# A change to a kernel

A Trainium2 kernel in raw Bass. Each change is traced through the code before it is run; then its result is given, and at the end why.

## The inputs

From the reference program:

~~~python
kernel_name = 'mk_xattn_seq_d4_seqx_r8_864a49'
~~~

The reference program's inputs, by name, type and shape:

~~~text
x: float32 [64, 64, 256]
ctx_1024: float32 [64, 64, 128]
pos_1xS: int32 [1, 64]
mask_BxS_ik0: int32 [64, 64]
mask_BxS2_bk0: bool [64, 64]
L0_xattn_W_mem: float32 [256, 128]
L0_xattn_W_gate: float32 [256, 512]
L0_xattn_b_gate: float32 [256]
L0_xattn_norm_w: float32 [256]
L1_xattn_ln_in_w: float32 [256]
L1_xattn_ln_post_attn_w: float32 [256]
L1_xattn_ln_post_cross_w: float32 [256]
L1_xattn_v_qkv: float32 [256, 768]
L1_xattn_l_qkv: float32 [256, 768]
L1_xattn_v_dense: float32 [256, 256]
L1_xattn_l_dense: float32 [256, 256]
L1_xattn_cq_w: float32 [256, 128]
L1_xattn_ckv_w: float32 [128, 256]
L1_xattn_cdense_w: float32 [128, 256]
L1_xattn_v_gate: float32 [256, 688]
L1_xattn_v_up: float32 [256, 688]
L1_xattn_v_down: float32 [688, 256]
L1_xattn_l_gate: float32 [256, 688]
L1_xattn_l_up: float32 [256, 688]
L1_xattn_l_down: float32 [688, 256]
L2_xattn_ln_q_g: float32 [256]
L2_xattn_ln_q_b: float32 [256]
L2_xattn_Wq: float32 [256, 1024]
L2_xattn_Wkv: float32 [128, 2048]
L2_xattn_Wo: float32 [1024, 256]
L2_xattn_attn_gate: float32 [1]
L2_xattn_ln_ff_g: float32 [256]
L2_xattn_ln_ff_b: float32 [256]
L2_xattn_W1: float32 [256, 1024]
L2_xattn_W2: float32 [1024, 256]
L2_xattn_ff_gate: float32 [1]
L3_xattn_ln_in_w: float32 [256]
L3_xattn_ln_post_attn_w: float32 [256]
L3_xattn_ln_post_cross_w: float32 [256]
L3_xattn_v_qkv: float32 [256, 768]
L3_xattn_l_qkv: float32 [256, 768]
L3_xattn_v_dense: float32 [256, 256]
L3_xattn_l_dense: float32 [256, 256]
L3_xattn_cq_w: float32 [256, 128]
L3_xattn_ckv_w: float32 [128, 256]
L3_xattn_cdense_w: float32 [128, 256]
L3_xattn_v_gate: float32 [256, 688]
L3_xattn_v_up: float32 [256, 688]
L3_xattn_v_down: float32 [688, 256]
L3_xattn_l_gate: float32 [256, 688]
L3_xattn_l_up: float32 [256, 688]
L3_xattn_l_down: float32 [688, 256]
~~~

## The kernel

This version passes the check below. Parts that the changes do not touch are left out, as marked.

~~~python
import numpy as np
import concourse.bass as bass
from concourse import mybir
from contextlib import ExitStack
F32 = mybir.dt.float32
F32R = mybir.dt.float32r
BF16 = mybir.dt.bfloat16
I32 = mybir.dt.int32
U8 = mybir.dt.uint8
ALU = mybir.AluOpType
ACT = mybir.ActivationFunctionType
AX = mybir.AxisListType
P = 128
B, S, D = 64, 64, 256
DC = 128
PAIRS = B // 2
CH = D // P
NH = 16
HD = D // NH
# ... lines 20 to 22 left out
J = NH // 2
I = 688
IC = -(-I // P)
FF = 4 * D
G = 4
GROUPS = PAIRS // G
GT = G * P
MASKED = -1.0e38
FIRST, LAST = 3, 26
TOK = B * S
# ... lines 33 to 40 left out
def constants():
# ... lines 42 to 48 left out
    inv = np.float32(1) / np.float32(10000) ** (np.arange(0, HD, 2, dtype=np.float32) / np.float32(HD))
# ... lines 50 to 61 left out
class Count:
    def __init__(self, handle, per=1):
        self.handle, self.per, self.base = handle, per, 0
    def at(self, units, extra=0):
        return units * self.per + (self.base + extra)
    def due(self, units, extra=0):
        return not isinstance(units, int) or units * self.per + extra > 0
    def close(self, units):
        self.base += self.per * units
def build(nc, t):
    with ExitStack() as ctx:
        def sb(name, shape, dt=F32, where=None):
            return (where or ctx).enter_context(nc.sbuf_tensor(name, shape, dt))
        def ps(name, cols=512):
            return ctx.enter_context(nc.psum_tensor(name, [P, cols], F32))
        def count(name, per=1):
            return Count(ctx.enter_context(nc.semaphore(name)), per)
        x_res = sb("x_res", [P, NT * D])
        ctx_all = sb("ctx_all", [P, TOK])
# ... lines 81 to 88 left out
        x_back = nc.dram_tensor("x_back", (TOK, D), F32, kind="Internal").ap()
        home_d = nc.dram_tensor("home_d", (NT * P, 1), I32, kind="Internal").ap()
        const = sb("const", [P, C_KEEP])
        ident_b = sb("ident_b", [P, P], BF16)
        causal_b = sb("causal_b", [P, S], BF16)
        block_b = sb("block_b", [P, P], BF16)
        keymask = sb("keymask", [P, PAIRS, S], BF16)
        rope = sb("rope", [P, 2 * HD])
        vm = sb("vm", [P, PAIRS, 2])
        half_neg = sb("half_neg", [P, G])
        eps6 = sb("eps6", [P, G])
        eps5 = sb("eps5", [P, G])
        stat = sb("stat", [P, 2, G])
        rstd = sb("rstd", [P, 2, G])
        km_raw = sb("km_raw", [P, PAIRS, S], U8)
        ident = const[:, C_IDENT:C_IDENT + P]
        pool_w = sb("pool_w", [P, 10 * 1024])
        def view(buf, at, *shape):
            v = buf[:, at:at + int(np.prod(shape))]
# ... lines 108 to 114 stand in the diff
        w_gated = (view(pool_w, 0, 2 * CH, 2, I), view(pool_w, 3 * CH * INNER, 2, IC, D), sb("f_w_ln", [P, CH]))
        w_latent = (view(pool_w, 0, CH, INNER), view(pool_w, CH * INNER, 2 * INNER), view(pool_w, 2 * CH * INNER, J, D),
                    sb("a2_ln", [P, 2, CH]), sb("a2_gate", [P, 2]))
        w_gelu = (view(pool_w, 3 * CH * INNER, CH, FF), view(pool_w, 3 * CH * INNER + CH * FF, FF // P, D), sb("f2_ln", [P, 2, CH]),
                  sb("f2_gate", [P, 2]))
        ps_all = ps("ps_all", 4096)
        ps_t, ps_a, ps_b = (ps_all[:, 512 * k:512 * k + 512] for k in range(3))
        ps_s = ps_all[:, 1536:2560]
        ps_p, ps_o, ps_d = (ps_all[:, 512 * k:512 * k + 512] for k in range(5, 8))
        ps_gu = ps_all[:, 512:512 + GU]
        ps_h = ps_all[:, 2048:2048 + IC * P]
# ... lines 126 to 132 stand in the diff
        aggr_ok = count("aggr_ok")
        eps_ok = count("eps_ok")
        rstd_ok = count("rstd_ok")
        mixw_ok = count("mixw_ok")
        xn_ok = count("xn_ok")
        xt_pe = count("xt_pe")
        xt_ok = count("xt_ok")
        qk_pe = count("qk_pe")
        rope1 = count("rope1")
        rope_ok = count("rope_ok")
        qkt_pe = count("qkt_pe")
        qkt_ok = count("qkt_ok")
        kx_ok = count("kx_ok")
        v_pe = count("v_pe")
        v_ok = count("v_ok")
        s_pe = count("s_pe", 2)
        max_ok = count("max_ok", 2)
        sub_ok = count("sub_ok", 2)
        exp_ok = count("exp_ok", 2)
        sum_ok = count("sum_ok", 2)
        inv_ok = count("inv_ok")
        prob_ok = count("prob_ok")
        pt_pe = count("pt_pe", 2)
        pt_ok = count("pt_ok", 2)
        pv_pe = count("pv_pe", 2)
        o_ok = count("o_ok", 2)
        d_pe = count("d_pe")
        sel_ok = count("sel_ok")
# ... lines 161 to 163 left out
        g_pe = count("g_pe")
# ... lines 165 to 174 left out
        ctx_ok = count("ctx_ok")
        wq_ok = count("wq_ok")
# ... lines 177 to 182 left out
        mix_ok = count("mix_ok")
        res_ok = count("res_ok")
        fill_ok = count("fill_ok", 16)
        home_put = count("home_put", 16)
        home_in = count("home_in", 16)
        sorted_put = count("sorted_put", 16)
        tile_in = [count(f"tile_in{u}", 32) for u in range(2)]
        back_put = count("back_put", 16)
        back_in = [count(f"back_in{u}", 16) for u in range(2)]
        gu_pe = count("gu_pe", 2)
# ... lines 193 to 200 stand in the diff
        def previous_done(eng):
            if res_ok.base > 0:
                eng.wait_ge(res_ok.handle, res_ok.at(0))
        def x_tile(p):
            return x_res[:, bass.ds(p * D, D)]
        def has_group2(g):
            return g < PAIRS // 2
        def k_units(p, b):
            return 4 * (p // 2 + 1) + 2 * (p % 2) + b + 1
        def steps(eng, step):
            for p in range(FIRST):
                step(p, p % 2)
            with eng.Fori(0, (LAST - FIRST + 1) // 2) as i:
                for u in range(2):
                    step(2 * i + (FIRST + u), (FIRST + u) % 2)
            for p in range(LAST + 1, PAIRS + 1):
                step(p, p % 2)
# ... lines 218 to 225 stand in the diff
            eng.dma_start(w_norm[:], t["L0_xattn_norm_w"].rearrange("(a n) -> a n", a=1).broadcast_to([P, D])) \
                .then_inc(sem, 16)
        def load_self(eng, sem, n):
            w_qkv, w_out, w_ln = w_self
            for e, x in enumerate("vl"):
                eng.dma_start(w_qkv[:, e * CH:e * CH + CH],
                              t[f"L{n}_xattn_{x}_qkv"].rearrange("(c p) n -> p c n", p=P)).then_inc(sem, 16)
                eng.dma_start(w_out[:, :, e], t[f"L{n}_xattn_{x}_dense"].rearrange("(c p) n -> p c n", p=P)) \
                    .then_inc(sem, 16)
            eng.dma_start(w_ln[:], t[f"L{n}_xattn_ln_in_w"]).then_inc(sem, 16)
        def load_cross(eng, sem, n):
            w_q, w_kv, w_out, w_ln = w_cross
            eng.dma_start(w_q[:], t[f"L{n}_xattn_cq_w"].rearrange("(c p) n -> p c n", p=P)).then_inc(sem, 16)
            eng.dma_start(w_kv[:], t[f"L{n}_xattn_ckv_w"]).then_inc(sem, 16)
            eng.dma_start(w_out[:], t[f"L{n}_xattn_cdense_w"]).then_inc(sem, 16)
            eng.dma_start(w_ln[:], t[f"L{n}_xattn_ln_post_cross_w"]).then_inc(sem, 16)
        def load_gated(eng, sem, n):
            w_in, w_down, w_ln = w_gated
            full = I // P * P
            for e, x in enumerate("vl"):
                for r, y in enumerate(("gate", "up")):
                    eng.dma_start(w_in[:, e * CH:e * CH + CH, r],
                                  t[f"L{n}_xattn_{x}_{y}"].rearrange("(c p) n -> p c n", p=P)).then_inc(sem, 16)
                down = t[f"L{n}_xattn_{x}_down"]
                eng.dma_start(w_down[:, e, 0:IC - 1], down[0:full, :].rearrange("(c p) n -> p c n", p=P)) \
                    .then_inc(sem, 16)
                eng.dma_start(w_down[0:I - full, e, IC - 1], down[full:I, :]).then_inc(sem, 16)
            eng.dma_start(w_ln[:], t[f"L{n}_xattn_ln_post_attn_w"]).then_inc(sem, 16)
        def load_latent(eng, sem):
            w_q, w_kv, w_out, ln, gate = w_latent
# ... lines 256 to 265 left out
        def load_gelu(eng, sem):
            w_in, w_out, ln, gate = w_gelu
# ... lines 268 to 414 left out
        def softmax_front(dve, mx, probs, p, u):
            s3 = ps_s[:].rearrange("p (h k) -> p h k", k=S)
            pr = probs[:, u].rearrange("p (h k) -> p h k", k=S)
# ... lines 418 to 428 left out
        def softmax_exp(act, probs, p, u, scale):
            for r in range(2):
                act.wait_ge(sub_ok.handle, sub_ok.at(p, r + 1))
                cols = slice(J * S * r, J * S * (r + 1))
# ... lines 433 to 442 left out
        def softmax_norm(pool, sm, probs, p, u):
            pool.wait_ge(inv_ok.handle, inv_ok.at(p + 1))
            pr = probs[:, u].rearrange("p (h k) -> p h k", k=S)
            nc.gpsimd.tensor_tensor(pr, pr, sm[:, u, 1].unsqueeze(2).broadcast_to([P, NH, S]), ALU.mult) \
                .then_inc(prob_ok.handle, 1)
        def prob_transposes(pe, probs, p, u):
            pe.wait_ge(prob_ok.handle, prob_ok.at(p + 1))
            for r, bank in enumerate((ps_p, ps_d)):
                if r == 0:
                    if pt_ok.due(p):
                        pe.wait_ge(pt_ok.handle, pt_ok.at(p))
                    if o_ok.due(p):
                        pe.wait_ge(o_ok.handle, o_ok.at(p))
                else:
                    if res_ok.due(p):
                        pe.wait_ge(res_ok.handle, res_ok.at(p))
                for j in range(4):
                    ins = nc.tensor.transpose(bank[:, j * P:j * P + P],
                                              probs[:, u, (4 * r + j) * P:(4 * r + j + 1) * P], ident)
                ins.then_inc(pt_pe.handle, 1)
        def prob_copies(act, pt, p):
            for r, bank in enumerate((ps_p, ps_d)):
                act.wait_ge(pt_pe.handle, pt_pe.at(p, r + 1))
                if r == 0:
                    if pv_pe.due(p):
                        act.wait_ge(pv_pe.handle, pv_pe.at(p))
                nc.scalar.activation(pt[:, 4 * r:4 * r + 4].rearrange("p j q -> p (j q)"), bank[:], ACT.Copy) \
# ... lines 470 to 722 stand in the diff
                        pool.indirect_dma_start(home_d, bass.IndirectOffsetOnAxis(slot_i[:, p:p + 1], 0),
# ... lines 724 to 750 stand in the diff
                    return sb(f"s{n}_{name}", shape, dt, own)
                w_qkv, w_out, w_ln = w_self
                HV = HD + 1
                VS = 3
                junk = ob("junk", [P, D])
                power = ob("power", [P, PAIRS])
                factor = ob("factor", [P, PAIRS])
# ... lines 758 to 770 left out
                mx = ob("mx", [P, 2, NH])
                inv = ob("inv", [P, 2, J])
                probs = ob("probs", [P, 2, NH * S])
                pt = ob("pt", [P, J, P])
# ... lines 775 to 792 left out
                def _(pe):
                    previous_done(pe)
                    def xt_(p):
# ... lines 796 to 838 left out
                    def scores(p):
# ... lines 840 to 965 left out
                    def pt_copy(p):
                        for r, bank in enumerate((ps_p, ps_d)):
                            act.wait_ge(pt_pe.handle, pt_pe.at(p, r + 1))
                            if r == 0 and pv_pe.due(p):
                                act.wait_ge(pv_pe.handle, pv_pe.at(p))
                            nc.scalar.activation(pt[:, 4 * r:4 * r + 4].rearrange("p j q -> p (j q)"), bank,
                                                 ACT.Copy).then_inc(pt_ok.handle, 1)
# ... lines 973 to 1142 left out
                def ob(name, shape, dt=F32):
                    return sb(f"c{n}_{name}", shape, dt, own)
# ... lines 1145 to 1175 left out
                    def xt_(p):
                        if xt_ok.due(p):
                            pe.wait_ge(xt_ok.handle, xt_ok.at(p))
                        for c in range(CH):
                            ins = nc.tensor.transpose(ps_t[:, c * P:c * P + P],
                                                      x_res[:, p * D + c * P:p * D + c * P + P], ident)
                        ins.then_inc(xt_pe.handle, 1)
# ... lines 1183 to 1280 left out
                    def xt_copy(p):
                        act.wait_ge(xt_pe.handle, xt_pe.at(p + 1))
                        if qk_pe.due(p - 1):
                            act.wait_ge(qk_pe.handle, qk_pe.at(p - 1))
                        nc.scalar.activation(xt[:, p % 2], ps_t[:, 0:CH * P], ACT.Copy).then_inc(xt_ok.handle, 1)
# ... lines 1286 to 1293 left out
                    def pt_copy(p):
                        for r, bank in enumerate((ps_p, ps_d)):
                            act.wait_ge(pt_pe.handle, pt_pe.at(p, r + 1))
                            if r == 0 and pv_pe.due(p):
                                act.wait_ge(pv_pe.handle, pv_pe.at(p))
                            nc.scalar.activation(pt[:, 4 * r:4 * r + 4].rearrange("p j q -> p (j q)"), bank,
                                                 ACT.Copy).then_inc(pt_ok.handle, 1)
# ... lines 1301 to 1436 left out
                def ob(name, shape, dt=F32):
                    return sb(f"a2_{name}", shape, dt, own)
# ... lines 1439 to 1650 left out
                    def v_copy(p):
                        act.wait_ge(v2_pe.handle, v2_pe.at(p, 1))
                        if pv_pe.due(p - 1):
                            act.wait_ge(pv_pe.handle, pv_pe.at(p - 1))
                        nc.scalar.activation(vb[p % 2][0][:], ps_a[:], ACT.Copy).then_inc(v_half.handle, 1)
# ... lines 1656 to 1699 left out
                    def rstd_(g):
                        pool.wait_ge(stat_ok.handle, stat_ok.at(2 * g + 2))
                        nc.gpsimd.tensor_tensor(var[:], mv[:, :, 1], eps5[:, 0:2], ALU.add).then_inc(eps_ok.handle, 1)
                        pool.wait_ge(eps_ok.handle, eps_ok.at(g + 1))
                        if xn_ok.due(2 * g):
                            pool.wait_ge(xn_ok.handle, xn_ok.at(2 * g))
                        nc.gpsimd.tensor_tensor(inv_std[:], var[:], half_neg[:, 0:2], ALU.pow).then_inc(rstd_ok.handle, 1)
# ... lines 1707 to 1747 left out
                    def v_copy(p):
                        dve.wait_ge(v2_pe.handle, v2_pe.at(p + 1))
                        if pv_pe.due(p - 1):
                            dve.wait_ge(pv_pe.handle, pv_pe.at(p - 1))
                        nc.vector.tensor_copy(vb[p % 2][1][:], ps_b[:]).then_inc(v_ok.handle, 1)
# ... lines 1753 to 1841 left out
        def gated_feed_forward(n, loaded, load_next, store=False):
            with ExitStack() as own:
                def ob(name, shape, dt=F32):
                    return sb(f"f{n}_{name}", shape, dt, own)
# ... lines 1846 to 2073 left out
        def gelu_feed_forward(loaded, load_next):
            M = FF // P
            with ExitStack() as own:
                def ob(name, shape, dt=F32):
                    return sb(f"f2_{name}", shape, dt, own)
# ... lines 2079 to 2141 left out
                    def step(g):
                        up(g)
                        down(g)
# ... lines 2145 to 2182 left out
                def _(pool):
                    previous_done(pool)
                    def rstd_(g):
                        pool.wait_ge(stat_ok.handle, stat_ok.at(g * G + G))
                        nc.gpsimd.tensor_tensor(stat[:, 1], mv[:, :, 1], eps5[:], ALU.add).then_inc(eps_ok.handle, 1)
                        pool.wait_ge(eps_ok.handle, eps_ok.at(g + 1))
                        if xn_ok.due(g * G):
                            pool.wait_ge(xn_ok.handle, xn_ok.at(g * G))
                        nc.gpsimd.tensor_tensor(rstd[:, 0], stat[:, 1], half_neg[:], ALU.pow).then_inc(rstd_ok.handle, 1)
                    def step(g):
                        if has_group(g + 1):
                            rstd_(g + 1)
# ... lines 2195 to 2197 left out
                def _(dve):
# ... lines 2199 to 2225 left out
                    def step(g):
# ... lines 2227 to 2258 left out
        def out_rows(g):
            return t["out"].rearrange("(n two) s d -> (two s) n d", two=2)[:, bass.ds(g * G, G), :]
        phases = [(layer0, None),
                  (lambda *w: self_attention(1, *w), lambda eng, sem: load_self(eng, sem, 1)),
                  (lambda *w: cross_attention(1, *w), lambda eng, sem: load_cross(eng, sem, 1)),
                  (lambda *w: gated_feed_forward(1, *w), lambda eng, sem: load_gated(eng, sem, 1)),
                  (latent_attention, load_latent),
                  (gelu_feed_forward, load_gelu),
                  (lambda *w: self_attention(3, *w), lambda eng, sem: load_self(eng, sem, 3)),
                  (lambda *w: cross_attention(3, *w), lambda eng, sem: load_cross(eng, sem, 3)),
                  (lambda *w: gated_feed_forward(3, *w, store=True), lambda eng, sem: load_gated(eng, sem, 3))]
        with nc.Block() as block:
            for k, (phase, _) in enumerate(phases):
# ... lines 2272 to 2278 left out
        "cdense_w", "v_gate", "v_up", "v_down", "l_gate", "l_up", "l_down"],
    2: ["ln_q_g", "ln_q_b", "Wq", "Wkv", "Wo", "attn_gate", "ln_ff_g", "ln_ff_b", "W1", "W2", "ff_gate"],
}
_WEIGHTS[3] = _WEIGHTS[1]
def kernel(**inputs):
    import concourse.bacc as bacc
# ... lines 2285 to 2291 stand in the diff
            a = np.asarray(inputs[f"L{n}_xattn_{w}"])
            host[f"L{n}_xattn_{w}"] = a.reshape(CH, P).T if w.startswith("ln_") else a
    host["consts"] = constants()
    nc = bacc.Bacc("TRN2", target_bir_lowering=False, num_devices=1)
    arrays, t = {}, {}
    for name, a in host.items():
        arrays[f"in_{name}"] = np.ascontiguousarray(a)
        t[name] = nc.dram_tensor(f"in_{name}", a.shape, mybir.dt.from_np(a.dtype), kind="ExternalInput").ap()
# ... lines 2300 to 2303 left out
~~~

## The check

Each version is built for the chip and then run in the instruction-level simulator with its race detector on. The run must end, and the outputs must be finite and agree with the reference within bounds. A version can fail by a data race, a semaphore race, a deadlock, NaN or inf, wrong values, a read of memory that it has not written, or a refusal by the build. The simulator fills memory that was never written with NaN and refuses most reads of bytes that still belong to an earlier tile. The race detector takes semaphore waits and drains, with what follows from them, as order. Queue order serves between TensorE's matmuls and transposes, except in the row-tile case below; on another engine it does not order a compute instruction's write after an earlier compute instruction's read, whatever the distance. It also counts as data races, when nothing orders them, two engines on one PSUM bank and 32-partition quadrant, reads included; two matmuls from different row tiles of one tiling mode into one bank and quadrant; and two Pool instructions in which different Q7 cores both read or both write the same 16 partitions, the cores being counted from each operand's start partition. A wait on an engine's compute instruction covers its earlier compute instructions. Most reads of SBUF or PSUM bytes last written under another tensor's name are refused, padding included.

## Change 1, to the kernel above

~~~diff
--- before.py
+++ after.py
@@ -108,7 +108,8 @@
             names = "abc"[:len(shape)]
             return v if len(shape) == 1 else v.rearrange(f"p ({' '.join(names)}) -> p {' '.join(names)}",
                                                          **dict(zip(names[1:], shape[1:])))
-        w_l0 = (view(pool_w, 0, D), view(pool_w, D, 2 * CH, D), view(pool_w, D + 2 * CH * D, D), view(pool_w, 2 * D + 2 * CH * D, D))
+        w_l0 = (view(pool_w, 0, D), view(pool_w, D, 2 * CH, D), view(pool_w, D + 2 * CH * D, D), view(pool_w, 2 * D + 2 * CH * D, D),
+                view(pool_w, 3 * D + 2 * CH * D, CH, DC))
         self_w = sb("self_w", [P, 2 * CH * 3 * D + CH * 2 * D])
         w_self = (view(self_w, 0, 2 * CH, 3 * D), view(self_w, 2 * CH * 3 * D, CH, 2, D), sb("s_w_ln", [P, CH]))
         w_cross = (sb("c_w_q", [P, CH, DC]), sb("c_w_kv", [P, 2 * DC]), sb("c_w_out", [P, D]), sb("c_w_ln", [P, CH]))
@@ -126,7 +127,9 @@
         shapes_in = count("shapes_in", 16)
         keymask_in = count("keymask_in", 16)
         weights_in = [count(f"weights_in{u}", 16) for u in range(2)]
-        ctx_in = [count(f"ctx_in{u}", 16) for u in range(2)]
+        rows_in_sem = [count(f"rows_in{u}", 16) for u in range(3)]
+        gx_pe, gx_ok, mc_ok, z_ok, th_ok, gated_ok = (
+            count(name) for name in ("gx_pe", "gx_ok", "mc_ok", "z_ok", "th_ok", "gated_ok"))
         stored = count("stored", 16)
         cold = count("cold")
         stat_ok = count("stat_ok")
@@ -193,8 +196,6 @@
         th_pe = count("th_pe")
         hpad_ok = count("hpad_ok")
         hlow_ok = count("hlow_ok")
-        def arrival(p, u, dmas):
-            return (p + (2 - u)) * (8 * dmas) + ctx_in[u].base
         def close(units, *used):
             for c in used:
                 c.close(units)
@@ -218,8 +219,9 @@
         def has(p):
             return not isinstance(p, int) or 0 <= p < PAIRS
         def load_l0(eng, sem):
-            w_mem, w_gate, bias, w_norm = w_l0
-            eng.dma_start(w_mem[:], t["W_mem_T"]).then_inc(sem, 16)
+            w_mem_t, w_gate, bias, w_norm, w_mem = w_l0
+            eng.dma_start(w_mem[:], t["W_mem"].rearrange("(c p) n -> p c n", p=P)).then_inc(sem, 16)
+            eng.dma_start(w_mem_t[:], t["W_mem_T"]).then_inc(sem, 16)
             eng.dma_start(w_gate[:], t["W_gate_T"].rearrange("(c p) n -> p c n", p=P)).then_inc(sem, 16)
             eng.dma_start(bias[:], t["L0_xattn_b_gate"].rearrange("(a n) -> a n", a=1).broadcast_to([P, D])) \
                 .then_inc(sem, 16)
@@ -470,253 +472,273 @@
                     .then_inc(pt_ok.handle, 1)
         def layer0(loaded, load_next):
             with ExitStack() as own:
-                w_mem, w_gate, bias, w_norm = w_l0
-                rows = sb("l0_rows", [P, 2, D + DC], F32, own)
-                xt = sb("l0_xt", [P, 2, 3 * P], F32, own)
-                mpt = sb("l0_mpt", [P, 2 * P], F32, own)
-                mp = sb("l0_mp", [P, 2, D], F32, own)
-                gx = sb("l0_gx", [P, PAIRS * D], F32, own)
-                mx = sb("l0_mx", [P, 2, 2], F32, own)
-                sm = sb("l0_sm", [P, 2, 2], F32, own)
-                pr = sb("l0_pr", [P, 2, 2, P], F32, own)
-                pt = sb("l0_pt", [P, P], F32, own)
-                mc = sb("l0_mc", [P, 2, D], F32, own)
-                mct = sb("l0_mct", [P, 2 * P], F32, own)
-                z = sb("l0_z", [P, 3, D], F32, own)
-                junk = sb("l0_junk", [P, D], F32, own)
+                def ob(name, shape, dt=F32):
+                    return sb(f"l0_{name}", shape, dt, own)
+                w_mem_t, w_gate, bias, w_norm, w_mem = w_l0
+                R, X, M, Z = 3, 3, 3, 3
+                rows = ob("rows", [P, R, D + DC])
+                xt = ob("xt", [P, X, 3 * P])
+                qt = ob("qt", [P, 2, P])
+                w_both = ob("w_both", [P, 2 * D])
+                both = ob("both", [P, M, 2 * D])
+                gx = ob("gx", [P, 4, D])
+                mx = ob("mx", [P, PAIRS])
+                neg = ob("neg", [P, PAIRS])
+                sm = ob("sm", [P, PAIRS])
+                inv = ob("inv", [P, PAIRS])
+                power = ob("power", [P, PAIRS])
+                shifted = ob("shifted", [P, PAIRS])
+                factor = ob("factor", [P, PAIRS])
+                pr = ob("pr", [P, 2, P])
+                pt = ob("pt", [P, 2, P])
+                mc = ob("mc", [P, 2, D])
+                z = ob("z", [P, 2, D])
+                th = ob("th", [P, 2, D])
+                gated = ob("gated", [P, D])
+                junk = ob("junk", [P, D])
                 SCALE = D ** -0.5
+                s_at = ps_s[:, 0:S]
+                out_banks = (ps_o, ps_s[:, 512:1024])
+                def col(buf, p):
+                    return buf[:, p:p + 1]
                 @block.sync
                 def _(sp):
                     previous_done(sp)
-                    def step(p, u):
-                        if has(p + 2):
-                            if xt_pe.due(p + 1):
-                                sp.wait_ge(xt_pe.handle, xt_pe.at(p + 1))
-                            sp.dma_start(rows[:, u, 0:D], x_flat[bass.ds((p + 2) * P, P), :]) \
-                                .then_inc(ctx_in[u].handle, 16)
-                            sp.dma_start(rows[:, u, D:D + DC], ctx_rows(p + 2)).then_inc(ctx_in[u].handle, 16)
-                            sp.dma_start(x_tile(p + 2), x_flat[bass.ds((p + 2) * P, P), :]) \
-                                .then_inc(ctx_in[u].handle, 16)
-                    for p in (-2, -1):
-                        step(p, p % 2)
+                    def load(p):
+                        if p >= R:
+                            sp.wait_ge(xt_pe.handle, xt_pe.at(p - R + 1))
+                        for to, rows_in in ((rows[:, p % R, 0:D], x_flat[p * P:p * P + P, :]),
+                                            (rows[:, p % R, D:D + DC], ctx_flat[p * P:p * P + P, :]),
+                                            (x_tile(p), x_flat[p * P:p * P + P, :])):
+                            sp.dma_start(to, rows_in).then_inc(rows_in_sem[p % R].handle, 16)
+                    for p in range(R):
+                        load(p)
                     km = t["mask_BxS2_bk0"].rearrange("(n two) k -> two n k", two=2)
                     for u in range(2):
                         sp.dma_start(km_raw[S * u:S * u + S], km[u:u + 1].broadcast_to([S, PAIRS, S])) \
                             .then_inc(keymask_in.handle, 16)
-                    steps(sp, step)
+                    for p in range(R, PAIRS):
+                        load(p)
                 @block.tensor
                 def _(pe):
                     previous_done(pe)
-                    pe.wait_ge(loaded.handle, loaded.at(0, 64))
-                    def xt_(p, u):
-                        pe.wait_ge(ctx_in[u].handle, arrival(p, u, 3))
+                    def xt_(p):
+                        pe.wait_ge(rows_in_sem[p % R].handle, rows_in_sem[p % R].at(3 * (p // R + 1)))
                         if xt_ok.due(p):
                             pe.wait_ge(xt_ok.handle, xt_ok.at(p))
                         for c in range(3):
-                            ins = nc.tensor.transpose(ps_t[:, c * P:c * P + P], rows[:, u, c * P:c * P + P], ident)
+                            ins = nc.tensor.transpose(ps_t[:, c * P:c * P + P], rows[:, p % R, c * P:c * P + P], ident)
                         ins.then_inc(xt_pe.handle, 1)
-                    def memory_t(p, u):
+                    def query(p):
                         pe.wait_ge(xt_ok.handle, xt_ok.at(p + 1))
                         if qkt_ok.due(p):
                             pe.wait_ge(qkt_ok.handle, qkt_ok.at(p))
                         for c in range(CH):
-                            ins = nc.tensor.matmul(ps_a[:, c * P:c * P + P], w_mem[:, c * P:c * P + P],
-                                                   xt[:, u, 2 * P:3 * P], start=True, stop=True)
+                            ins = nc.tensor.matmul(ps_a[:, 0:P], w_mem[:, c], xt[:, p % X, c * P:c * P + P],
+                                                   start=(c == 0), stop=(c == CH - 1))
                         ins.then_inc(qk_pe.handle, 1)
-                    def memory(p, u):
+                    def memory(p):
                         if v_ok.due(p):
                             pe.wait_ge(v_ok.handle, v_ok.at(p))
-                        nc.tensor.matmul(ps_b[:, 0:D], xt[:, u, 2 * P:3 * P], w_mem[:], start=True, stop=True)
+                        nc.tensor.matmul(ps_d[:], xt[:, p % X, 2 * P:3 * P], w_both[:], start=True, stop=True) \
+                            .then_inc(v_pe.handle, 1)
+                    def gate_x(p):
+                        if gx_ok.due(p):
+                            pe.wait_ge(gx_ok.handle, gx_ok.at(p))
                         for c in range(CH):
-                            ins = nc.tensor.matmul(ps_b[:, D:2 * D], xt[:, u, c * P:c * P + P], w_gate[:, c],
+                            ins = nc.tensor.matmul(ps_b[:, 0:D], xt[:, p % X, c * P:c * P + P], w_gate[:, c],
                                                    start=(c == 0), stop=(c == CH - 1))
-                        ins.then_inc(v_pe.handle, 1)
-                    def scores(p, u):
+                        ins.then_inc(gx_pe.handle, 1)
+                    def scores(p):
                         pe.wait_ge(qkt_ok.handle, qkt_ok.at(p + 1))
                         if exp_ok.due(p):
                             pe.wait_ge(exp_ok.handle, exp_ok.at(p))
-                        nc.tensor.matmul(ps_s[:, 0:P], ident_b[:], block_b[:], start=True, stop=False)
-                        for c in range(CH):
-                            ins = nc.tensor.matmul(ps_s[:, 0:P], xt[:, u, c * P:c * P + P], mpt[:, c * P:c * P + P],
-                                                   start=False, stop=(c == CH - 1))
+                        for b in range(2):
+                            cols = slice(S * b, S * b + S)
+                            ins = nc.tensor.matmul(s_at[cols], qt[:, p % 2, cols],
+                                                   xt[:, p % X, 2 * P + S * b:2 * P + S * b + S], start=True, stop=True)
                         ins.then_inc(s_pe.handle, 2)
-                    def probs_t(p, u):
-                        pe.wait_ge(prob_ok.handle, prob_ok.at(p + 1))
+                    def probs_t(p):
+                        pe.wait_ge(exp_ok.handle, exp_ok.at(p + 1))
                         if pt_ok.due(p):
                             pe.wait_ge(pt_ok.handle, pt_ok.at(p))
-                        nc.tensor.transpose(ps_p[:, 0:P], pr[:, u, 1], ident).then_inc(pt_pe.handle, 2)
-                    def context(p, u):
+                        nc.tensor.transpose(ps_p[:, 0:P], pr[:, p % 2], ident).then_inc(pt_pe.handle, 2)
+                    def context(p):
                         pe.wait_ge(pt_ok.handle, pt_ok.at(p + 1))
                         pe.wait_ge(v_ok.handle, v_ok.at(p + 1))
-                        if o_ok.due(p):
-                            pe.wait_ge(o_ok.handle, o_ok.at(p))
-                        nc.tensor.matmul(ps_o[:, 0:D], pt[:], mp[:, u], start=True, stop=True) \
-                            .then_inc(pv_pe.handle, 1)
-                    def context_t(p, u):
-                        pe.wait_ge(o_ok.handle, o_ok.at(p, 1))
-                        for c in range(CH):
-                            ins = nc.tensor.transpose(ps_o[:, D + c * P:D + c * P + P], mc[:, u, c * P:c * P + P], ident)
-                        ins.then_inc(pv_pe.handle, 1)
-                    def gate(p, u):
-                        pe.wait_ge(o_ok.handle, o_ok.at(p + 1))
-                        if sel_ok.due(p):
-                            pe.wait_ge(sel_ok.handle, sel_ok.at(p))
-                        for c in range(CH):
-                            ins = nc.tensor.matmul(ps_d[:, 0:D], mct[:, c * P:c * P + P], w_gate[:, CH + c],
-                                                   start=(c == 0), stop=(c == CH - 1))
-                        ins.then_inc(d_pe.handle, 1)
-                    def step(p, u):
-                        v = 1 - u
+                        if mc_ok.due(p - 1):
+                            pe.wait_ge(mc_ok.handle, mc_ok.at(p - 1))
+                            pe.wait_ge(z_ok.handle, z_ok.at(p - 1))
+                        nc.tensor.matmul(out_banks[p % 2][:], pt[:, p % 2], both[:, p % M], start=True, stop=True) \
+                            .then_inc(pv_pe.handle, 2)
+                    xt_(0)
+                    pe.wait_ge(loaded.handle, loaded.at(0, 80))
+                    for c in range(CH):
+                        ins = nc.tensor.matmul(ps_b[:, D:2 * D], w_mem[:, c], w_gate[:, CH + c],
+                                               start=(c == 0), stop=(c == CH - 1))
+                    ins.then_inc(g_pe.handle, 1)
+                    query(0)
+                    xt_(1)
+                    pe.wait_ge(wq_ok.handle, wq_ok.at(2))
+                    memory(0)
+                    gate_x(0)
+                    for p in range(PAIRS + 1):
                         if has(p):
-                            scores(p, u)
+                            scores(p)
                         if has(p - 1):
-                            probs_t(p - 1, v)
+                            probs_t(p - 1)
                         if has(p + 1):
-                            memory_t(p + 1, v)
+                            query(p + 1)
+                            memory(p + 1)
+                        if has(p + 2):
+                            xt_(p + 2)
+                        if has(p + 1):
+                            gate_x(p + 1)
                         if has(p - 1):
-                            context(p - 1, v)
-                        if has(p + 1):
-                            memory(p + 1, v)
-                        if has(p - 1):
-                            context_t(p - 1, v)
-                        if has(p + 2):
-                            xt_(p + 2, u)
-                        if has(p - 1):
-                            gate(p - 1, v)
-                    xt_(0, 0)
-                    memory_t(0, 0)
-                    memory(0, 0)
-                    xt_(1, 1)
-                    steps(pe, step)
+                            context(p - 1)
                 @block.scalar
                 def _(act):
                     previous_done(act)
                     load_next(act)
-                    def xt_copy(p, u):
+                    def xt_copy(p):
                         act.wait_ge(xt_pe.handle, xt_pe.at(p + 1))
+                        if p >= X:
+                            act.wait_ge(gx_pe.handle, gx_pe.at(p - X + 1))
+                            act.wait_ge(s_pe.handle, s_pe.at(p - X + 1))
+                            act.wait_ge(ctx_ok.handle, ctx_ok.at(p - X + 1))
+                        nc.scalar.activation(xt[:, p % X], ps_t[:, 0:3 * P], ACT.Copy).then_inc(xt_ok.handle, 1)
+                    def q_copy(p):
+                        act.wait_ge(qk_pe.handle, qk_pe.at(p + 1))
+                        if s_pe.due(p - 1):
+                            act.wait_ge(s_pe.handle, s_pe.at(p - 1))
+                        nc.scalar.activation(qt[:, p % 2], ps_a[:, 0:P], ACT.Copy).then_inc(qkt_ok.handle, 1)
+                    def exp_(p):
+                        act.wait_ge(sub_ok.handle, sub_ok.at(p + 1))
+                        if p == 0:
+                            act.wait_ge(cold.handle, cold.at(1))
+                        if pt_pe.due(p - 1):
+                            act.wait_ge(pt_pe.handle, pt_pe.at(p - 1))
+                        for b in range(2):
+                            cols = slice(S * b, S * b + S)
+                            nc.scalar.activation(pr[cols, p % 2, cols], s_at[cols], ACT.Exp, bias=neg[cols, p:p + 1],
+                                                 scale=SCALE, accum_out=sm[cols, p:p + 1]).then_inc(exp_ok.handle, 1)
+                    def pt_copy(p):
+                        act.wait_ge(pt_pe.handle, pt_pe.at(p + 1))
+                        if pv_pe.due(p - 1):
+                            act.wait_ge(pv_pe.handle, pv_pe.at(p - 1))
+                        nc.scalar.activation(pt[:, p % 2], ps_p[:, 0:P], ACT.Copy).then_inc(pt_ok.handle, 2)
+                    def context_copy(p):
+                        act.wait_ge(z_ok.handle, z_ok.at(p + 1))
+                        if gated_ok.due(p - 1):
+                            act.wait_ge(gated_ok.handle, gated_ok.at(p - 1))
+                        nc.scalar.activation(mc[:, p % 2], out_banks[p % 2][:, 0:D], ACT.Copy, scale=col(inv, p)) \
+                            .then_inc(mc_ok.handle, 1)
+                    def tanh_(p):
+                        act.wait_ge(z_ok.handle, z_ok.at(p + 1))
+                        if gated_ok.due(p - 1):
+                            act.wait_ge(gated_ok.handle, gated_ok.at(p - 1))
+                        nc.scalar.activation(th[:, p % 2], z[:, p % 2], ACT.Tanh, scale=0.5).then_inc(th_ok.handle, 1)
+                    def square(p):
+                        act.wait_ge(mix_ok.handle, mix_ok.at(p + 1))
+                        if stat_ok.due(p):
+                            act.wait_ge(stat_ok.handle, stat_ok.at(p))
+                        nc.scalar.activation(junk[:], x_tile(p), ACT.Square, scale=D ** -0.5, accum_out=col(power, p)) \
+                            .then_inc(stat_ok.handle, 1)
+                    xt_copy(0)
+                    q_copy(0)
+                    xt_copy(1)
+                    for p in range(PAIRS + 3):
                         if has(p - 1):
-                            if s_pe.due(p - 1):
-                                act.wait_ge(s_pe.handle, s_pe.at(p - 1))
-                            if v_pe.due(p - 1):
-                                act.wait_ge(v_pe.handle, v_pe.at(p - 1))
-                            if ctx_ok.due(p - 1):
-                                act.wait_ge(ctx_ok.handle, ctx_ok.at(p - 1))
-                        nc.scalar.activation(xt[:, u], ps_t[:, 0:3 * P], ACT.Copy).then_inc(xt_ok.handle, 1)
-                    def mpt_copy(p):
-                        act.wait_ge(qk_pe.handle, qk_pe.at(p + 1))
-                        if s_pe.due(p):
-                            act.wait_ge(s_pe.handle, s_pe.at(p))
-                        nc.scalar.activation(mpt[:], ps_a[:, 0:2 * P], ACT.Copy).then_inc(qkt_ok.handle, 1)
-                    def step(p, u):
-                        v = 1 - u
+                            pt_copy(p - 1)
                         if has(p - 2):
-                            act.wait_ge(sel_ok.handle, sel_ok.at(p - 1))
-                            nc.scalar.activation(z[:, 1], z[:, 0], ACT.Tanh, scale=0.5).then_inc(rope1.handle, 1)
-                        if has(p - 1):
-                            act.wait_ge(pt_pe.handle, pt_pe.at(p))
-                            if pv_pe.due(p - 1):
-                                act.wait_ge(pv_pe.handle, pv_pe.at(p - 1))
-                            nc.scalar.activation(pt[:], ps_p[:, 0:P], ACT.Copy).then_inc(pt_ok.handle, 2)
+                            tanh_(p - 2)
+                            context_copy(p - 2)
                         if has(p):
-                            act.wait_ge(sub_ok.handle, sub_ok.at(p + 1))
-                            if prob_ok.due(p - 1):
-                                act.wait_ge(prob_ok.handle, prob_ok.at(p - 1))
-                            nc.scalar.activation(pr[:, u, 0], ps_s[:, 0:P], ACT.Exp, bias=mx[:, u, 1:2],
-                                                 scale=SCALE, accum_out=sm[:, u, 0:1]).then_inc(exp_ok.handle, 2)
+                            exp_(p)
+                        if has(p + 1):
+                            q_copy(p + 1)
+                        if has(p + 2):
+                            xt_copy(p + 2)
                         if has(p - 2):
-                            act.wait_ge(mix_ok.handle, mix_ok.at(p - 1))
-                            if eps_ok.due(p - 3):
-                                act.wait_ge(eps_ok.handle, eps_ok.at(p - 3))
-                            if stat_ok.due(p - 2):
-                                act.wait_ge(stat_ok.handle, stat_ok.at(p - 2))
-                            nc.scalar.activation(junk[:], x_tile(p - 2), ACT.Square, scale=D ** -0.5,
-                                                 accum_out=stat[:, u, 0:1]).then_inc(stat_ok.handle, 1)
-                        if has(p + 1):
-                            mpt_copy(p + 1)
-                        if has(p - 1):
-                            act.wait_ge(pv_pe.handle, pv_pe.at(p - 1, 1))
-                            if mix_ok.due(p - 2):
-                                act.wait_ge(mix_ok.handle, mix_ok.at(p - 2))
-                            nc.scalar.activation(mc[:, v], ps_o[:, 0:D], ACT.Copy).then_inc(o_ok.handle, 1)
-                        if has(p - 1):
-                            act.wait_ge(pv_pe.handle, pv_pe.at(p))
-                            if d_pe.due(p - 1):
-                                act.wait_ge(d_pe.handle, d_pe.at(p - 1))
-                            nc.scalar.activation(mct[:], ps_o[:, D:D + 2 * P], ACT.Copy).then_inc(o_ok.handle, 1)
-                        if has(p + 2):
-                            xt_copy(p + 2, u)
-                    xt_copy(0, 0)
-                    mpt_copy(0)
-                    xt_copy(1, 1)
-                    steps(act, step)
-                    step(PAIRS + 1, 1)
+                            square(p - 2)
                 @block.vector
                 def _(dve):
                     previous_done(dve)
-                    dve.wait_ge(loaded.handle, loaded.at(0, 64))
-                    def v_copy(p, u):
+                    nc.vector.memset(pr[:].rearrange("p u k -> p (u k)"), 0.0).then_inc(cold.handle, 1)
+                    dve.wait_ge(loaded.handle, loaded.at(0, 80))
+                    nc.vector.tensor_copy(w_both[:, 0:D], w_mem_t[:]).then_inc(wq_ok.handle, 1)
+                    dve.wait_ge(g_pe.handle, g_pe.at(1))
+                    nc.vector.tensor_copy(w_both[:, D:2 * D], ps_b[:, D:2 * D]).then_inc(wq_ok.handle, 1)
+                    def gate_z(p):
+                        dve.wait_ge(pv_pe.handle, pv_pe.at(p + 1))
+                        dve.wait_ge(inv_ok.handle, inv_ok.at(p + 1))
+                        dve.wait_ge(gx_ok.handle, gx_ok.at(p + 1))
+                        if th_ok.due(p - 1):
+                            dve.wait_ge(th_ok.handle, th_ok.at(p - 1))
+                        nc.vector.scalar_tensor_tensor(z[:, p % 2], out_banks[p % 2][:, D:2 * D], col(inv, p), gx[:, p % 4],
+                                                       ALU.mult, ALU.add).then_inc(z_ok.handle, 1)
+                    def max_(p):
+                        dve.wait_ge(s_pe.handle, s_pe.at(p + 1))
+                        nc.vector.tensor_reduce(col(mx, p), s_at, op=ALU.max, axis=AX.X).then_inc(max_ok.handle, 2)
+                        dve.wait_ge(max_ok.handle, max_ok.at(p + 1))
+                        nc.vector.tensor_scalar(col(neg, p), col(mx, p), -SCALE, None, ALU.mult).then_inc(sub_ok.handle, 2)
+                    def memory_copy(p):
                         dve.wait_ge(v_pe.handle, v_pe.at(p + 1))
-                        if pv_pe.due(p - 2, 1):
-                            dve.wait_ge(pv_pe.handle, pv_pe.at(p - 2, 1))
-                        nc.vector.tensor_tensor(gx[:, bass.ds(p * D, D)], ps_b[:, D:2 * D], bias[:], ALU.add) \
-                            .then_inc(kx_ok.handle, 1)
-                        nc.vector.tensor_copy(mp[:, u], ps_b[:, 0:D]).then_inc(v_ok.handle, 1)
-                    def step(p, u):
-                        v = 1 - u
+                        if pv_pe.due(p - M + 1):
+                            dve.wait_ge(pv_pe.handle, pv_pe.at(p - M + 1))
+                        nc.vector.tensor_copy(both[:, p % M], ps_d[:]).then_inc(v_ok.handle, 1)
+                    def gate_x_bias(p):
+                        dve.wait_ge(gx_pe.handle, gx_pe.at(p + 1))
+                        if z_ok.due(p - 3):
+                            dve.wait_ge(z_ok.handle, z_ok.at(p - 3))
+                        nc.vector.tensor_tensor(gx[:, p % 4], ps_b[:, 0:D], bias[:], ALU.add).then_inc(gx_ok.handle, 1)
+                    def inverse(p):
+                        dve.wait_ge(exp_ok.handle, exp_ok.at(p + 1))
+                        nc.vector.reciprocal(col(inv, p), col(sm, p)).then_inc(inv_ok.handle, 1)
+                    def add_gated(p):
+                        dve.wait_ge(th_ok.handle, th_ok.at(p + 1))
+                        dve.wait_ge(mc_ok.handle, mc_ok.at(p + 1))
+                        if mix_ok.due(p):
+                            dve.wait_ge(mix_ok.handle, mix_ok.at(p))
+                        nc.vector.scalar_tensor_tensor(gated[:], th[:, p % 2], 1.0, mc[:, p % 2], ALU.add, ALU.mult) \
+                            .then_inc(gated_ok.handle, 1)
+                        dve.wait_ge(gated_ok.handle, gated_ok.at(p + 1))
+                        nc.vector.scalar_tensor_tensor(x_tile(p), gated[:], 0.5, x_tile(p), ALU.mult, ALU.add) \
+                            .then_inc(mix_ok.handle, 1)
+                    def normed(p):
+                        dve.wait_ge(rstd_ok.handle, rstd_ok.at(p + 1))
+                        nc.vector.scalar_tensor_tensor(x_tile(p), x_tile(p), col(factor, p), w_norm[:],
+                                                       ALU.mult, ALU.mult).then_inc(res_ok.handle, 1)
+                    memory_copy(0)
+                    gate_x_bias(0)
+                    for p in range(PAIRS + 4):
                         if has(p - 2):
-                            dve.wait_ge(d_pe.handle, d_pe.at(p - 1))
-                            if rope1.due(p - 2):
-                                dve.wait_ge(rope1.handle, rope1.at(p - 2))
-                            dve.wait_ge(kx_ok.handle, kx_ok.at(p - 1))
-                            nc.vector.tensor_tensor(z[:, 0], ps_d[:, 0:D], gx[:, bass.ds((p - 2) * D, D)], ALU.add) \
-                                .then_inc(sel_ok.handle, 1)
+                            gate_z(p - 2)
                         if has(p):
-                            dve.wait_ge(s_pe.handle, s_pe.at(p + 1))
-                            nc.vector.tensor_reduce(mx[:, u, 0:1], ps_s[:, 0:P], op=ALU.max, axis=AX.X) \
-                                .then_inc(max_ok.handle, 2)
-                            dve.wait_ge(max_ok.handle, max_ok.at(p + 1))
-                            nc.vector.tensor_scalar(mx[:, u, 1:2], mx[:, u, 0:1], -SCALE, None, ALU.mult) \
-                                .then_inc(sub_ok.handle, 2)
+                            max_(p)
+                        if has(p + 1):
+                            memory_copy(p + 1)
+                        if p == 1:
+                            dve.wait_ge(keymask_in.handle, 32)
+                            nc.vector.tensor_scalar(keymask[:], km_raw[:], 1.0, -MASKED, ALU.subtract, ALU.mult)
                         if has(p - 2):
-                            dve.wait_ge(rope1.handle, rope1.at(p - 1))
-                            nc.vector.scalar_tensor_tensor(z[:, 2], z[:, 1], 1.0, mc[:, u], ALU.add, ALU.mult) \
-                                .then_inc(aggr_ok.handle, 1)
-                            dve.wait_ge(aggr_ok.handle, aggr_ok.at(p - 1))
-                            nc.vector.scalar_tensor_tensor(x_tile(p - 2), z[:, 2], 0.5, x_tile(p - 2),
-                                                           ALU.mult, ALU.add).then_inc(mix_ok.handle, 1)
+                            add_gated(p - 2)
                         if has(p):
-                            dve.wait_ge(exp_ok.handle, exp_ok.at(p + 1))
-                            nc.vector.reciprocal(sm[:, u, 1:2], sm[:, u, 0:1]).then_inc(inv_ok.handle, 1)
-                            dve.wait_ge(inv_ok.handle, inv_ok.at(p + 1))
-                            if pt_pe.due(p - 1):
-                                dve.wait_ge(pt_pe.handle, pt_pe.at(p - 1))
-                            nc.vector.tensor_scalar(pr[:, u, 1], pr[:, u, 0], sm[:, u, 1:2], None, ALU.mult) \
-                                .then_inc(prob_ok.handle, 1)
+                            inverse(p)
                         if has(p + 1):
-                            v_copy(p + 1, v)
-                        if has(p - 2):
-                            dve.wait_ge(rstd_ok.handle, rstd_ok.at(p - 1))
-                            dve.wait_ge(stat_ok.handle, stat_ok.at(p - 1))
-                            nc.vector.scalar_tensor_tensor(x_tile(p - 2), x_tile(p - 2), rstd[:, u, 0:1],
-                                                           w_norm[:], ALU.mult, ALU.mult).then_inc(res_ok.handle, 1)
-                    v_copy(0, 0)
-                    dve.wait_ge(keymask_in.handle, 32)
-                    nc.vector.tensor_scalar(keymask[:], km_raw[:], 1.0, -MASKED, ALU.subtract, ALU.mult)
-                    steps(dve, step)
-                    step(PAIRS + 1, 1)
+                            gate_x_bias(p + 1)
+                        if has(p - 3):
+                            normed(p - 3)
                 @block.gpsimd
                 def _(pool):
                     previous_done(pool)
-                    def step(p, u):
-                        if has(p - 2):
-                            pool.wait_ge(stat_ok.handle, stat_ok.at(p - 1))
-                            nc.gpsimd.tensor_tensor(stat[:, u, 1:2], stat[:, u, 0:1], eps6[:, 0:1], ALU.add) \
-                                .then_inc(eps_ok.handle, 1)
-                            pool.wait_ge(eps_ok.handle, eps_ok.at(p - 1))
-                            if res_ok.due(p - 3):
-                                pool.wait_ge(res_ok.handle, res_ok.at(p - 3))
-                            nc.gpsimd.tensor_tensor(rstd[:, u, 0:1], stat[:, u, 1:2], half_neg[:, 0:1], ALU.pow) \
-                                .then_inc(rstd_ok.handle, 1)
+                    def rstd_(p):
+                        pool.wait_ge(stat_ok.handle, stat_ok.at(p + 1))
+                        nc.gpsimd.tensor_tensor(col(shifted, p), col(power, p), eps6[:, 0:1], ALU.add) \
+                            .then_inc(eps_ok.handle, 1)
+                        pool.wait_ge(eps_ok.handle, eps_ok.at(p + 1))
+                        nc.gpsimd.tensor_tensor(col(factor, p), col(shifted, p), half_neg[:, 0:1], ALU.pow) \
+                            .then_inc(rstd_ok.handle, 1)
                     def put_home(p):
                         if p == 0:
                             pool.wait_ge(fill_ok.handle, fill_ok.at(2))
@@ -724,27 +746,27 @@
                                                 token_i[:, p:p + 1], None).then_inc(home_put.handle, 16)
                     def keep_context(p):
                         pool.wait_ge(xt_ok.handle, xt_ok.at(p + 1))
-                        nc.gpsimd.tensor_copy(ctx_all[:, p * P:p * P + P], xt[:, p % 2, 2 * P:3 * P]) \
+                        nc.gpsimd.tensor_copy(ctx_all[:, p * P:p * P + P], xt[:, p % X, 2 * P:3 * P]) \
                             .then_inc(ctx_ok.handle, 1)
                     for p in range(PAIRS + 2):
-                        if p < PAIRS:
+                        if has(p):
                             keep_context(p)
-                        step(p, p % 2)
+                        if has(p - 2):
+                            rstd_(p - 2)
                         if 6 <= p:
                             put_home(p - 6)
                     for p in range(PAIRS - 4, PAIRS):
                         put_home(p)
-                loaded.base += 64
-                for c in ctx_in:
-                    c.base += 24 * PAIRS
-                close(PAIRS, stat_ok, aggr_ok, eps_ok, rstd_ok, xt_pe, xt_ok, qk_pe, rope1, qkt_ok, kx_ok,
-                      v_pe, v_ok, s_pe, max_ok, sub_ok, exp_ok, inv_ok, prob_ok, pt_pe, pt_ok, pv_pe, o_ok, d_pe,
-                      sel_ok, mix_ok, res_ok, ctx_ok)
+                loaded.base += 80
+                for u, c in enumerate(rows_in_sem):
+                    c.close(3 * len(range(u, PAIRS, R)))
+                close(1, cold, g_pe)
+                close(2, wq_ok)
+                close(PAIRS, stat_ok, eps_ok, rstd_ok, xt_pe, xt_ok, qk_pe, qkt_ok, gx_pe, gx_ok, v_pe, v_ok, s_pe, max_ok,
+                      sub_ok, exp_ok, inv_ok, pt_pe, pt_ok, pv_pe, mc_ok, z_ok, th_ok, gated_ok, mix_ok, res_ok, ctx_ok)
         x_flat = t["x"].rearrange("b s d -> (b s) d")
         out_flat = t["out"].rearrange("b s d -> (b s) d")
         ctx_flat = t["ctx_1024"].rearrange("b s d -> (b s) d")
-        def ctx_rows(p):
-            return ctx_flat[bass.ds(p * P, P), :]
         def self_attention(n, loaded, load_next):
             with ExitStack() as own:
                 def ob(name, shape, dt=F32):
@@ -2285,7 +2307,8 @@
     from concourse.bass_utils import run_bass_kernel_spmd
     host = {n: np.asarray(inputs[n]) for n in ("x", "ctx_1024", "pos_1xS", "mask_BxS_ik0")}
     host["mask_BxS2_bk0"] = np.asarray(inputs["mask_BxS2_bk0"])
-    host["W_mem_T"] = np.asarray(inputs["L0_xattn_W_mem"]).T
+    host["W_mem"] = np.asarray(inputs["L0_xattn_W_mem"])
+    host["W_mem_T"] = host["W_mem"].T
     host["W_gate_T"] = np.asarray(inputs["L0_xattn_W_gate"]).T
     for n, names in _WEIGHTS.items():
         for w in names:
~~~

### Trace

1. Hunks in order.
 - `w_l0` gains a view of pool_w at 3D+2·CH·D, shape [CH, DC], columns 1792 to 2048.
 - `ctx_in` becomes three `rows_in_sem`; six new semaphores are added; `arrival` is removed.
 - `load_l0` issues five DMAs instead of four.
 - `layer0` is rewritten: rows and xt in three slots, `both` in three, gx in four; pr, pt, mc, z, th in two; per-pair columns mx, neg, sm, inv, power, shifted, factor.
 - Banks: ps_t=0, ps_a=1, ps_b=2, s_at in bank 3, ps_s[:,512:1024]=bank 4, ps_p=5, ps_o=6, ps_d=7.
 - Closes are rewritten, `ctx_rows` is dropped, and host gains W_mem.

2. Weights. Offsets are 0..256, 256..768, 768..1024, 1024..1280 for the old four in D=256: w_mem_t 0, w_gate D to D+2·CH·D = 256 to 1280, bias 1280 to 1536, norm 1536 to 1792, w_mem 1792 to 2048. pool_w has 10240 columns. There are five DMAs of 16, so 80; `loaded.at(0, 80)` and `loaded.base += 80` agree. W_mem_T is [DC, D] for `w_mem[:]` of shape [P, D], so W_mem is [256,128], and `(c p) n -> p c n` gives [128,2,128], matching the view.

3. Algebra. The query puts W_mem[c-chunk] as lhsT [d,128 j] against xt[:, c] [d, tokens], giving qt[j, token] = W_mem^T x^T. Scores = qt^T · ctx^T, correct since memory = ctx·W_mem^T. The fold at `ps_b[:, D:2 * D]` is lhsT w_mem[:, c] [d in chunk c, j] times w_gate[:, CH+c] [d, 256], giving [j, 256] = W_mem^T·W_gate_T lower half. Then ctx·that is memory·gate. Probabilities commute with this, and 1/sum is a row scale. The result is right.

4. Loads. Trip p≥3 waits xt_pe ≥ p-2, so the transposes of p-3 have read slot p%3. The three DMAs share one semaphore; xt_(p) waits 48·(p//3+1). Could increments of the next use of the slot fill the count? Load p+3 is issued only after xt_pe of p, which itself waited for the full count. No mixing. x_tile(p) also is covered by that wait, and DVE reaches it transitively through later matmuls. The close counts are 11, 11, 10 for u=0,1,2, times 3: these DMA counts are right for 32 pairs. Nothing printed later uses rows_in_sem again.

5. PE opening. xt_(0), then the loaded wait, fold into bank 2 columns 256:512, g_pe. query(0) waits xt_ok 1. xt_(1) waits xt_ok 1. `wq_ok.at(2)` orders DVE's read of bank 2 before gate_x(0) writes bank 2. wq_ok is used elsewhere and closed here by 2; base starts at 0 in the first phase. `ident` and the block's constants are loaded in unseen lines, used similarly before. Does PE wait on constants through `loaded`? Both old and new xt_ rely on the unseen start; the old version waited loaded 64 before its first transpose, and the new xt_(0) runs before `loaded`. Whether const arrives before this block is in left-out lines.

6. Main PE loop at p=0: scores(0) waits qkt_ok 1; then query(1) waits xt_ok 2 and qkt_ok 1; memory(1) waits v_ok 1; xt_(2) waits xt_ok 2; gate_x(1) waits gx_ok 1. At p=1: scores(1) waits qkt_ok 2 and exp_ok.at(1)=2 units of increment. exp_ok has per 2; exp_ increments 1 for each half, so 2 per pair. probs_t(0) waits exp_ok 2 after; consistent. pt_pe increments by 2 and pt_ok by 2. s_pe 2, max_ok 2, sub_ok 2, pv_pe 2: all per 2. o_ok is not used.

7. The score matmuls write `s_at[cols]`, partitions 0:64 then 64:128, with lhsT qt[:, p%2, cols], K=128, M=64. The Trainium skill's TensorE page takes the column tile from the output's start partition, at 0 or 64: legal. Both use full rows, so no row-tile conflict. The zero region is quadrant-wise, so start=True on the second leaves the first alone. `ps_s[:, 0:S]` is bank 3 and the only inhabitant. The s_pe increment sits on the second matmul; completion is in order.

8. Bank 3 users: PE write, DVE max_, ACT exp_. exp_ waits sub_ok, whose instruction follows max_ok wait; the reduce is finished. PE's scores(p+1) waits exp_ok(p). Closed. Masking: the block matrix is replaced by per-half keys and zeros off the diagonal in pr, zeroed once by DVE with `cold`; exp_ writes only diagonal blocks at `pr[cols, p % 2, cols]`. ACT waits `cold.at(1)` at p=0. The slot is reused after `pt_pe.at(p-1)`, pair p-2's transpose. pt thus holds zeros off-block. Good.

9. accum_out into sm columns: per-half partitions, unique column per pair. `inverse` waits exp_ok(p+1), full 2. neg is written by tensor_scalar before sub_ok. Zeros with an exp bias AP: [64,1], matched partitions.

10. Bank 1: query(p) waits qkt_ok(p), copy of p-1. Slot qt p%2 waits s_pe(p-1), the scores of p-2. Bank 0: xt_(p) waits xt_ok(p). xt slot p%3 on ACT waits gx_pe, s_pe and ctx_ok of p-3; memory(p-3) and query(p-3) come earlier on PE than gate_x(p-3), covered by that wait. scores likewise. Pool's keep_context covered.

11. Bank 7: memory(p) waits v_ok(p); DVE memory_copy waits v_pe(p+1). Slot both p%3 waits pv_pe(p-2): context of p-3. `memory` writes 512 columns: one bank. memory(1) at p=0 reads xt[1], covered by query(1)'s wait. Bank 2: gate_x(p) waits gx_ok(p). gx slot p%4 waits z_ok(p-3), gate_z of p-4.

12. Banks 6 and 4: context(p) writes out_banks[p%2]; waits mc_ok.at(p-1) and z_ok.at(p-1), pair p-2's two readers. `due` handles p=0,1. gate_z(p) reads the bank on DVE first; ACT's context_copy waits z_ok(p+1). No concurrent reads. context_copy reads inv: written before z_ok, as gate_z waits inv_ok. Bank 4 has no other user here. gate_z has one PSUM input (gx is SBUF); legal.

13. z slot: gate_z(p) waits th_ok(p-1). th slot: tanh_ waits gated_ok(p-1), covering add_gated of p-2. mc the same. gated: add_gated(p) waits mix_ok(p). x_tile(p): square waits mix_ok(p+1); normed waits rstd_ok, which follows stat_ok, so the square's read is ordered. junk's WAW waits stat_ok(p). rstd_ on Pool: distinct columns; eps_ok waited between; stat_ok for power. Same-core Pool ops with different columns: keep_context and rstd_ writes differ in bytes.

14. Deadlock, cross-engine order. ACT iteration p: pt_copy(p-1), tanh(p-2), copy(p-2), exp(p), q_copy(p+1), xt_copy(p+2), square(p-2). DVE: gate_z(p-2), max(p), memory_copy(p+1), add_gated(p-2), inverse(p), gate_x_bias(p+1), normed(p-3). PE: scores(p), probs_t(p-1), query(p+1), memory(p+1), xt_(p+2), gate_x(p+1), context(p-1).
 - p=2: DVE gate_z(0) needs context(0), PE's p=1 tail. That needs pt_copy(0), ACT p=1 head, v_ok(1), done. PE p=1 needs query(2): qkt_ok(2), xt_ok(3), which is ACT p=0's xt_copy(2); memory(2): v_ok(2), DVE p=0; gate_x(2): gx_ok(2), DVE p=0 tail after inverse(0), needing exp(0). Fine.
 - ACT p=2 pt_copy(1) needs probs_t(1), PE p=2 after scores(2), which needs exp(1), ACT p=1. Fine. tanh(0) needs gate_z(0). exp(2) needs max(2) after gate_z(0). 
 - ACT p=1 xt_copy(3) needs gx_pe 1, s_pe 1, ctx_ok 1. xt_(3) is on PE p=1 after memory(2). Fine. PE p=2 query(3) needs xt_copy(3). Fine.
 - DVE add_gated(0) at p=2 needs mc_ok(1), ACT p=2 head. square(0) then; normed(0) at DVE p=3 needs Pool rstd_(0). Pool keep_context(2) precedes rstd_(0); at p=2 needs xt_ok 3. ACT xt_copy(4) at p=2 needs ctx_ok(2). Fine.

15. End trips: ACT to p=34 is range(35), enough for square(31) at 33; DVE range(36) covers normed(31) at 34; PE range(33) covers context(31); Pool range(34) covers rstd_(31). put_home runs p=6..33 giving 0..27, then 28..31. Counts are 32 for each closed name.

16. keymask: tensor_scalar at p==1 has no semaphore, as before; a later reader follows res_ok. DVE's completion covers earlier instructions. km_raw's DMAs are issued after load 2. Semaphore `keymask_in` expects 32. Fine.

17. Semaphore leftovers: names no longer used (aggr_ok, rope1, kx_ok, prob_ok, o_ok, d_pe, sel_ok) keep the base they enter with, unincremented here, and later phases close their own. `cold` existed before; if earlier setup incremented it, exp_'s wait would shift, but neither base nor user is printed. prob_ok in the later phases starts from base 0: consistent. `previous_done` keys on res_ok.base, closed 32.

18. The zeroing memset in DVE: pr is a fresh allocation; no prior reader. Space: the old gx alone was 8192 columns (32 KiB) and is now 1024; SBUF shrinks. Later phases reading w_self preloads are untouched. PE opening reads `ident` without `loaded`: rows_in_sem does not cover const. The setup's const wait is unprinted, but DVE setup tensors ident_b and block_b are derived from const before this block's Pool uses (eps6, half_neg), which also carry no in-block wait in either version, so a preceding ordered setup is indicated though not proved.

19. Forecast: every printed buffer and bank reuse has a closing wait. The riskiest new access is context's write into alternating banks 4 and 6 beside DVE and ACT readers, closed by `z_ok.at(p - 1)` and `mc_ok.at(p - 1)`, with ACT's read closed by `z_ok.at(p + 1)`. The residual risk is the unseen setup for `ident` and `cold`. A pass is expected.

Verdict before the run: it passes the check (chance of passing: 75 in 100).

### Result

The version passed the check. It also gave the right result on a Trainium2 chip.

## Why change 1 passed

A near version failed with a data race:

~~~text
PsumBankConflict: PSUM bank conflict (core 0): DVE READ(ps_all) and the earlier Activation READ(ps_all) both use PSUM bank 6, partitions 0-31, and nothing orders them: the earlier instruction is Activation instruction #23 and engine DVE is only synchronized with Activation instructions through #20.
Prior Instruction I-1149 : ACT Activation wait:S[inv_ok]>=1 out=[dt.float32@l0_mc_set:[[512, 128], [1, 256]]] in=[dt.float32@ps_all_set+3072:[[4096, 128], [1, 256]], 0, dt.float32@l0_inv_set:[[32, 128], [1, 1]], 0] func=ActivationFunctionType.Copy  update:S[mc_ok]++1
[cut]
~~~

From that version to this one:

~~~diff
--- before.py
+++ after.py
@@ -629,6 +629,5 @@
                         nc.scalar.activation(pt[:, p % 2], ps_p[:, 0:P], ACT.Copy).then_inc(pt_ok.handle, 2)
                     def context_copy(p):
-                        act.wait_ge(pv_pe.handle, pv_pe.at(p + 1))
-                        act.wait_ge(inv_ok.handle, inv_ok.at(p + 1))
+                        act.wait_ge(z_ok.handle, z_ok.at(p + 1))
                         if gated_ok.due(p - 1):
                             act.wait_ge(gated_ok.handle, gated_ok.at(p - 1))
@@ -650,10 +649,9 @@
                     xt_copy(1)
                     for p in range(PAIRS + 3):
-                        if has(p - 2):
-                            context_copy(p - 2)
                         if has(p - 1):
                             pt_copy(p - 1)
                         if has(p - 2):
                             tanh_(p - 2)
+                            context_copy(p - 2)
                         if has(p):
                             exp_(p)
~~~

The change breaks most easily in the banks where `context` puts its 512 columns. DVE's `gate_z` reads columns D to 2D and ACT's `context_copy` reads columns 0 to D of the same `out_banks[p % 2]`. The columns are disjoint, but the bank and quadrants are the same. The rule comes from the check, and the Trainium skill's PSUM page agrees: a ScalarE read and a VectorE read of one bank and quadrant at once collide.

What keeps them apart is `act.wait_ge(z_ok.handle, z_ok.at(p + 1))`, in `context_copy` and just before it in `tanh_`, since `gate_z(p)` increments `z_ok`. Reuse two pairs later is closed by PE's waits on `mc_ok.at(p - 1)` and `z_ok.at(p - 1)`.

The near version waited on `pv_pe` and `inv_ok` there in place of `z_ok`, so both engines could read as soon as `context` ended. Its message shows this: the ACT Copy into `l0_mc` from `ps_all` offset 3072 (512·6, bank 6) waits on `inv_ok` at 1, and DVE is synchronized only through ACT #20, not #23. The DVE read is likely `gate_z(0)`, which the message does not name. Moving `context_copy` behind `tanh_` orders the pair as well, because `tanh_` waits on the same `z_ok` count earlier in ACT's queue; either edit alone would be enough.

The trace in hindsight. The forecast was right. Step 12 decided it: ACT's read of the bank waits `z_ok(p+1)`, and PE's rewrite waits for both readers of pair p-2. Step 2 first says "256..768, 768..1024, 1024..1280 for the old four". `w_gate` is 256 to 1280, bias 1280 to 1536 and norm 1536 to 1792, as the same step then states. It also names `w_mem[:]` as the [P, D] destination of W_mem_T, which is `w_mem_t[:]`. Step 15 says "Counts are 32 for each closed name", but `cold` and `g_pe` close 1, `wq_ok` 2, and the load semaphores 33, 33 and 30 units. Steps 5, 17 and 18 rested on left-out lines for `ident`, `cold` and `g_pe`; the pass settles those doubts for the check, and the chip run gave the right result.

To carry over. When a change lets VectorE and ScalarE read different columns of one matmul output, check that one read waits on the other's semaphore, not merely on the matmul's, because the bank and quadrant are shared.
